# Reordered attention-side scheduling, and the feed-forward weight preparation split into per-matrix loads, absolute sums, totals and ternary quantisation

A Trainium2 kernel in raw Bass, reviewed for correctness before it was run.

## The reference

~~~python
import numpy as np
import jax
import jax.numpy as jnp
def _softmax(x, axis=-1):
    return jax.nn.softmax(x, axis=axis)
def _gelu(x):
    return jax.nn.gelu(x, approximate=True)
def _silu(x):
    return jax.nn.silu(x)
def _sigmoid(x):
    return jax.nn.sigmoid(x)
def _layernorm(x, axis=-1, eps=1e-05):
    m = jnp.mean(x, axis=axis, keepdims=True)
    v = jnp.var(x, axis=axis, keepdims=True)
    return (x - m) / jnp.sqrt(v + eps)
def _scatter_add(tgt, idx, src, axis=0):
    return tgt.at[idx].add(src)
def _segment_sum(src, seg, n):
    return jax.ops.segment_sum(src, seg, n)
kernel_name = 'mk_flamingo_gated_d1_seqx_r4_8085e8'
def setup_inputs(seed: int=0):
    np.random.seed(seed)
    _w = jnp.asarray
    def _rec_inputs():
        import jax
        import jax.numpy as jnp
        _rk = jax.random.key(seed)
        x = -0.0003929 + 0.9999 * jax.random.normal(jax.random.fold_in(_rk, 1), (32, 100, 512), jnp.float32)
        _lenS = 100 - jax.random.randint(jax.random.fold_in(_rk, 7), (32,), 0, max(1, 100 // 4) + 1, jnp.int32)
        _lenS2 = 361 - jax.random.randint(jax.random.fold_in(_rk, 8), (32,), 0, max(1, 361 // 4) + 1, jnp.int32)
        _ctx_1024P = jax.random.normal(jax.random.fold_in(_rk, 11), (32, 16, 256), jnp.float32)
        _ctx_1024c = jax.random.dirichlet(jax.random.fold_in(_rk, 511), 0.3 * jnp.ones((16,), jnp.float32), (32, 361))
        _ctx_1024t = jnp.einsum('bsk,bkd->bsd', _ctx_1024c, _ctx_1024P)
        _ctx_1024t = _ctx_1024t * jax.lax.rsqrt(jnp.mean(jnp.square(_ctx_1024t)) + 1e-12) * 0.953939
        ctx_1024 = 0.000227908 + 0.99994 * (_ctx_1024t + 0.3 * jax.random.normal(jax.random.fold_in(_rk, 611), (32, 361, 256), jnp.float32))
        _g = jax.random.normal(jax.random.fold_in(_rk, 9001), (2, 1), jnp.float32)
        _g = jnp.sign(_g) * jnp.maximum(jnp.abs(_g), 1.0) + (_g == 0) * 1.0
        g_xattn = _g[0]
        g_ffn = _g[1]
        return (x, ctx_1024, g_xattn, g_ffn)
    x, ctx_1024, g_xattn, g_ffn = _rec_inputs()
    def _L0_xattn_setup():
        import jax, jax.numpy as jnp
        import numpy as np
        EPS = 1e-05
        def rmsnorm(x, g, eps=EPS):
            var = jnp.mean(jnp.square(x), axis=-1, keepdims=True)
            return x * jax.lax.rsqrt(var + eps) * g
        key = jax.random.key(seed)
        ks = jax.random.split(key, 8)
        B, Sq, Skv = (2, 1024, 128)
        dim, cdim, H, D = (512, 256, 16, 128)
        inner = H * D
        s = lambda f: 1.0 / np.sqrt(f)
        return {'hidden_states': jax.random.normal(ks[0], (B, Sq, dim), jnp.float32), 'encoder_hidden_states': jax.random.normal(ks[1], (B, Skv, cdim), jnp.float32), 'Wq': jax.random.normal(ks[2], (dim, inner), jnp.float32) * s(dim), 'Wk': jax.random.normal(ks[3], (cdim, inner), jnp.float32) * s(cdim), 'Wv': jax.random.normal(ks[4], (cdim, inner), jnp.float32) * s(cdim), 'Wo': jax.random.normal(ks[5], (inner, dim), jnp.float32) * s(inner), 'gq': jnp.ones((D,), jnp.float32), 'gk': jnp.ones((D,), jnp.float32)}
    _L0_xattn_all = _L0_xattn_setup()
    _L0_xattn_in = {k: v for k, v in _L0_xattn_all.items() if k in ('Wq', 'Wk', 'Wv', 'Wo', 'gq', 'gk')}
    del _L0_xattn_all
    def _L0_ffn_setup():
        import jax, jax.numpy as jnp
        import numpy as np
        EPS = 1e-05
        def _weight_quant(w):
            scale = jnp.clip(jnp.mean(jnp.abs(w)), EPS, None)
            wq = jnp.clip(jnp.round(w / scale), -1.0, 1.0) * scale
            return w + jax.lax.stop_gradient(wq - w)
        def _act_quant(x):
            scale = 127.0 / jnp.clip(jnp.max(jnp.abs(x), axis=-1, keepdims=True), EPS, None)
            xq = jnp.clip(jnp.round(x * scale), -128.0, 127.0) / scale
            return x + jax.lax.stop_gradient(xq - x)
        def _bitlinear(x, w):
            return jnp.einsum('...i,oi->...o', _act_quant(x), _weight_quant(w))
        key = jax.random.key(seed)
        k1, k2, k3, k4 = jax.random.split(key, 4)
        d_model, d_ffn = (512, 2048)
        B, S = (4, 512)
        x = jax.random.normal(k1, (B, S, d_model), dtype=jnp.float32)
        w_gate = jax.random.normal(k2, (d_ffn, d_model), dtype=jnp.float32) * d_model ** (-0.5)
        w_up = jax.random.normal(k3, (d_ffn, d_model), dtype=jnp.float32) * d_model ** (-0.5)
        w_down = jax.random.normal(k4, (d_model, d_ffn), dtype=jnp.float32) * d_ffn ** (-0.5)
        return {'x': x, 'w_gate': w_gate, 'w_up': w_up, 'w_down': w_down}
    _L0_ffn_all = _L0_ffn_setup()
    _L0_ffn_in = {k: v for k, v in _L0_ffn_all.items() if k in ('w_gate', 'w_up', 'w_down')}
    del _L0_ffn_all
    return {'x': x, 'ctx_1024': ctx_1024, 'g_xattn': g_xattn, 'g_ffn': g_ffn, 'L0_xattn_Wq': _L0_xattn_in['Wq'], 'L0_xattn_Wk': _L0_xattn_in['Wk'], 'L0_xattn_Wv': _L0_xattn_in['Wv'], 'L0_xattn_Wo': _L0_xattn_in['Wo'], 'L0_xattn_gq': _L0_xattn_in['gq'], 'L0_xattn_gk': _L0_xattn_in['gk'], 'L0_ffn_w_gate': _L0_ffn_in['w_gate'], 'L0_ffn_w_up': _L0_ffn_in['w_up'], 'L0_ffn_w_down': _L0_ffn_in['w_down']}
def reference(x, ctx_1024, g_xattn, g_ffn, L0_xattn_Wq, L0_xattn_Wk, L0_xattn_Wv, L0_xattn_Wo, L0_xattn_gq, L0_xattn_gk, L0_ffn_w_gate, L0_ffn_w_up, L0_ffn_w_down):
    import jax
    import jax.numpy as jnp
    def _L0_xattn_ref(hidden_states, encoder_hidden_states, Wq, Wk, Wv, Wo, gq, gk):
        import jax, jax.numpy as jnp
        import numpy as np
        EPS = 1e-05
        def rmsnorm(x, g, eps=EPS):
            var = jnp.mean(jnp.square(x), axis=-1, keepdims=True)
            return x * jax.lax.rsqrt(var + eps) * g
        B, Sq, _ = hidden_states.shape
        Skv = encoder_hidden_states.shape[1]
        D = gq.shape[0]
        H = Wq.shape[1] // D
        scale = 1.0 / np.sqrt(D)
        q = (hidden_states @ Wq).reshape(B, Sq, H, D)
        k = (encoder_hidden_states @ Wk).reshape(B, Skv, H, D)
        v = (encoder_hidden_states @ Wv).reshape(B, Skv, H, D)
        q = rmsnorm(q, gq)
        k = rmsnorm(k, gk)
        scores = jnp.einsum('bqhd,bkhd->bhqk', q, k) * scale
        attn = jax.nn.softmax(scores, axis=-1)
        out = jnp.einsum('bhqk,bkhd->bqhd', attn, v)
        out = out.reshape(B, Sq, H * D)
        return out @ Wo
    def _L0_ffn_ref(x, w_gate, w_up, w_down):
        import jax, jax.numpy as jnp
        import numpy as np
        EPS = 1e-05
        def _weight_quant(w):
            scale = jnp.clip(jnp.mean(jnp.abs(w)), EPS, None)
            wq = jnp.clip(jnp.round(w / scale), -1.0, 1.0) * scale
            return w + jax.lax.stop_gradient(wq - w)
        def _act_quant(x):
            scale = 127.0 / jnp.clip(jnp.max(jnp.abs(x), axis=-1, keepdims=True), EPS, None)
            xq = jnp.clip(jnp.round(x * scale), -128.0, 127.0) / scale
            return x + jax.lax.stop_gradient(xq - x)
        def _bitlinear(x, w):
            return jnp.einsum('...i,oi->...o', _act_quant(x), _weight_quant(w))
        gate = _bitlinear(x, w_gate)
        up = _bitlinear(x, w_up)
        return _bitlinear(jax.nn.silu(gate) * up, w_down)
    x = x + jnp.tanh(g_xattn[0]) * _L0_xattn_ref(_layernorm(x, axis=-1), ctx_1024, L0_xattn_Wq, L0_xattn_Wk, L0_xattn_Wv, L0_xattn_Wo, L0_xattn_gq, L0_xattn_gk)
    x = x + jnp.tanh(g_ffn[0]) * _L0_ffn_ref(_layernorm(x, axis=-1), L0_ffn_w_gate, L0_ffn_w_up, L0_ffn_w_down)
    return x
_drawn_inputs = setup_inputs
def setup_inputs(seed=0):
    import zlib
    import numpy as np
    out = dict(_drawn_inputs(seed))
    spreads = {'L0_xattn_gq': (1.0, 0.2), 'L0_xattn_gk': (1.0, 0.569)}
    factors = {}
    for name, (base, spread) in spreads.items():
        noise = np.random.default_rng([zlib.crc32(name.encode()), seed]).standard_normal(out[name].shape)
        drawn = base * np.exp(spread * noise) if base else spread * noise
        out[name] = jnp.asarray(drawn.astype(out[name].dtype))
    for name, factor in factors.items():
        out[name] = (out[name] * factor).astype(out[name].dtype)
    return out
~~~

## The kernel before

This version passed the check below.

Parts that the change does not touch are left out, as marked.

~~~python
import concourse.bass as bass
from concourse import mybir
from contextlib import ExitStack
F32 = mybir.dt.float32
BF16 = mybir.dt.bfloat16
ALU = mybir.AluOpType
ACT = mybir.ActivationFunctionType
AX_X = mybir.AxisListType.X
EPS = 1e-5
ROUND = 1.5 * 2.0 ** 23
QMAX = 127.0
def started(value):
    return not isinstance(value, int) or value > 0
def product(pe, out, w_hi, w_lo, m_hi, m_lo, first, last):
    pe.matmul(out, w_hi, m_hi, start=first, stop=False)
    pe.matmul(out, w_hi, m_lo, start=False, stop=False)
    return pe.matmul(out, w_lo, m_hi, start=False, stop=last)
def attention_block(nc, x, ctx, g_xattn, wq, wk, wv, wo, gq, gk, x1):
    B, SQ, DM = x.shape
    _, SK, DC = ctx.shape
    D = gq.shape[0]
    INNER = wq.shape[1]
    H = INNER // D
    P = 128
    PAIRS = B // 2
    QT = 2 * SQ
    G = 4
    NG = H // G
    UNITS = 2 * NG
    CM = DM // P
    CC = DC // P
    KVT = -(-SK // P)
    KV = [min(P, SK - t * P) for t in range(KVT)]
    SKP = SK + SK % 2
    NT = DM // P
# ... lines 36 to 53 left out
    AT_FIRST = {k: n for n, k in enumerate(first_uses)}
    AT_LOOP = {k: n for n, k in enumerate(shared_uses(True))}
    AT_LAST = {k: n for n, k in enumerate(shared_uses(False))}
    USES = len(AT_LOOP)
# ... lines 58 to 72 left out
    with ExitStack() as stack:
        def sb(name, shape, dt):
            return stack.enter_context(nc.sbuf_tensor(name, shape, dt))
        def sem(name):
            return stack.enter_context(nc.semaphore(name))
# ... lines 78 to 110 left out
        def bank(name):
            return stack.enter_context(nc.psum_tensor(name, [P, 512], F32))
# ... lines 113 to 141 left out
        PER = INNER // DM
# ... lines 143 to 149 left out
        def _(sp):
# ... lines 151 to 163 left out
            def store(i, b):
                sp.wait_ge(shared_free, use(i, ("yt", b))[0] + 1)
                sp.dma_start(x1[bass.ds((i * 2 + b) * SQ, SQ), :], xres[:, b, :]).then_inc(x1_out[b], 16)
            for b in range(2):
                load_ctx(0, b)
                load_x(0, b, xin, x_in)
            for n, (src, hi, lo) in enumerate(pieces):
                if n >= 2:
                    sp.wait_ge(w_lo_done, n - 1)
                sp.dma_start(staged(n, hi), src).then_inc(w_in[n % 2], 16)
            for b in range(2):
                load_x(0, b, xres, xres_in)
# ... lines 176 to 194 left out
        def _(eng):
# ... lines 196 to 220 left out
            def scores(i, u, h):
# ... lines 222 to 226 left out
                product(pe, score_ps[h % 2][0:SQ, 0:SK], qT_hi[:, h, qs], qT_lo[:, h, qs],
                        kT_hi[:, h, 0:SK], kT_lo[:, h, 0:SK], True, True).then_inc(scored, 1)
            def turn_probs(i, u, h):
                eng.wait_ge(prob_done, i * (UNITS * G) + (G * u + h + 1))
# ... lines 231 to 380 left out
        def _(eng):
# ... lines 382 to 396 left out
            def softmax_exp(i, u, h):
# ... lines 398 to 400 left out
                act.activation(prob[:, v % 2, h, 0:SK], score_ps[h % 2][0:SQ, 0:SK], ACT.Exp,
                               bias=nbias[:, col:col + 1], scale=qrs[:, v // 2 % 2, r:r + 1],
                               accum_out=den[:, col:col + 1]).then_inc(exp_done, 1)
            def normalise(i, u, h):
                col = G * (u % UNITS) + h
                eng.wait_ge(rden_done, i * (UNITS * G) + (G * u + h + 1))
# ... lines 407 to 431 left out
                eng.wait_ge(shared_done, n + 1)
                copy(oT_hi[:, hg * G + h, :], shared_ps[k][:, 0:QT]).then_inc(o_hi_done, 1)
            def side(i, u, h, last_pair):
                if u % 2 == 1:
                    heads_out_hi(i, u // 2, h)
                elif more_queries(u, last_pair):
                    queries_hi(i, u // 2 + 1, h)
            def pair(i, last_pair):
                for u in range(UNITS):
                    ahead1, ahead2, ahead3 = (u + k < UNITS or not last_pair for k in (1, 2, 3))
                    if ahead1:
                        softmax_exp(i, u + 1, 0), softmax_exp(i, u + 1, 1)
                    mixed_hi(i, u, 0), mixed_hi(i, u, 1)
                    if ahead1:
                        softmax_exp(i, u + 1, 2), softmax_exp(i, u + 1, 3)
                        normalise(i, u + 1, 0), normalise(i, u + 1, 1)
                    if ahead3:
                        square_keys(i, u + 3, 0)
                    if ahead2:
                        turn_keys_hi(i, u + 2, 0), turn_keys_hi(i, u + 2, 1)
                    side(i, u, 0, last_pair)
                    if ahead1:
                        normalise(i, u + 1, 2), normalise(i, u + 1, 3)
                    if ahead3:
                        square_keys(i, u + 3, 1)
                    if ahead2:
                        turn_keys_hi(i, u + 2, 2), turn_keys_hi(i, u + 2, 3)
                    side(i, u, 1, last_pair)
                    if ahead3:
                        square_keys(i, u + 3, 2)
                    if ahead1:
                        turn_probs_hi(i, u + 1, 0), turn_probs_hi(i, u + 1, 1)
                    side(i, u, 2, last_pair), side(i, u, 3, last_pair)
                    if ahead1:
                        turn_probs_hi(i, u + 1, 2), turn_probs_hi(i, u + 1, 3)
                    if not last_pair and u == UNITS - 5:
                        turn_ctx_hi(i, 0)
                    if not last_pair and u == UNITS - 3:
                        turn_ctx_hi(i, 1), turn_x_hi(i, 0), turn_x_hi(i, 1)
            eng.wait_ge(small_in, 48)
            act.activation(gate[:, :], g_row[:, 2:3], ACT.Tanh).then_inc(gate_ready, 1)
            turn_ctx_hi(-1, 0), turn_ctx_hi(-1, 1), turn_x_hi(-1, 0), turn_x_hi(-1, 1)
            for n, (src, hi, lo) in enumerate(pieces):
                eng.wait_ge(w_in[n % 2], 16 * (n // 2 + 1))
                copy(hi, staged(n, hi)).then_inc(w_hi_done, 1)
            eng.wait_ge(gqk_ready, 1)
# ... lines 478 to 497 left out
        def _(eng):
# ... lines 499 to 501 left out
            def sum_keys(i, u, t):
# ... lines 503 to 505 left out
                dve.tensor_reduce(kss[0:KV[t], k, :], ksq[0:KV[t], k, :].rearrange("p (h d) -> p h d", h=G),
                                  AX_X, ALU.add).then_inc(kss_done, 1)
            def scale_keys(i, u, t):
                n = i * (UNITS * KVT) + (KVT * u + t)
# ... lines 510 to 512 left out
                dve.tensor_tensor(khat[0:KV[t], u % 2, t, :].rearrange("p (h d) -> p h d", h=G),
                                  keys_ps[k][0:KV[t], :].rearrange("p (h d) -> p h d", h=G),
                                  rs, ALU.mult).then_inc(khat_done, 1)
            def turn_keys_lo(i, u, h):
                eng.wait_ge(turn_hi, key_turn(i, u, h) + 1)
                low(kT_lo[:, h, 0:SK], turn_ps[h % 2][:, 0:SK], kT_hi[:, h, 0:SK]).then_inc(turn_lo, 1)
            def turn_probs_lo(i, u, h):
                eng.wait_ge(turn_hi, prob_turn(i, u, h) + 1)
                cols = slice(h * SQ, (h + 1) * SQ)
                low(pT_lo[:, :, cols], turn_ps[h % 2][:, 0:KVT * SQ].rearrange("p (t q) -> p t q", t=KVT),
                    pT_hi[:, :, cols]).then_inc(turn_lo, 1)
            def row_max(i, u, h):
                v = u % UNITS
# ... lines 526 to 529 left out
                dve.tensor_reduce(nmax[:, col:col + 1], score_ps[h % 2][0:SQ, 0:SK], AX_X, ALU.max,
                                  negate=True).then_inc(nmax_done, 1)
                eng.wait_ge(nmax_done, n)
                dve.tensor_tensor(nbias[:, col:col + 1], nmax[:, col:col + 1], qrs[:, v // 2 % 2, r:r + 1],
                                  ALU.mult).then_inc(nbias_done, 1)
            def row_sum(i, u, h):
                col = G * (u % UNITS) + h
                eng.wait_ge(exp_done, i * (UNITS * G) + (G * u + h + 1))
                dve.reciprocal(rden[:, col:col + 1], den[:, col:col + 1]).then_inc(rden_done, 1)
            def mixed_lo(i, u, c):
                n, k = use(i, ("u", u, c))
                eng.wait_ge(u_hi_done, i * (UNITS * CC) + (u * CC + c + 1))
                cols = slice((u % 2) * SQ, (u % 2 + 1) * SQ)
                low(uT_lo[:, c, :, cols], shared_ps[k][:, 0:G * SQ].rearrange("p (h q) -> p h q", h=G),
                    uT_hi[:, c, :, cols]).then_inc(shared_free, 1)
            def turn_ctx_lo(i, b):
                for c in range(CC):
                    n, k = use(i, ("ctx", b, c))
                    eng.wait_ge(ctxT_hi_done, ((i + 1) * 2 + b) * CC + c + 1)
                    low(ctxT_lo[:, b, c, 0:SK], shared_ps[k][:, 0:SK],
                        ctxT_hi[:, b, c, 0:SK]).then_inc(shared_free, 1)
            def turn_x_lo(i, b):
                n, k = use(i, ("x", b))
                eng.wait_ge(xT_hi_done, (i + 1) * 2 + b + 1)
                cols = slice(b * SQ, (b + 1) * SQ)
                low(xT_lo[:, :, cols], shared_ps[k][:, 0:CM * SQ].rearrange("p (c q) -> p c q", c=CM),
                    xT_hi[:, :, cols]).then_inc(shared_free, 1)
            def x_stats(i, b):
                eng.wait_ge(x_in[b], (i + 2) * 16)
                dve.bn_stats(ln_st[:, b, :], xin[:, b, :]).then_inc(ln_st_done, 1)
                eng.wait_ge(ln_st_done, (i + 1) * 2 + b + 1)
                eng.sem_inc(dve_passed, 1)
                dve.bn_aggr(ln_mv[:, b, :], ln_st[:, b, :]).then_inc(ln_mv_done, 1)
            def layernorm(i, b):
                eng.wait_ge(ln_rstd_done, (i + 1) * 2 + b + 1)
                dve.tensor_scalar(xin[:, b, :], xin[:, b, :], ln_mv[:, b, 0:1], ln_rstd[:, b:b + 1],
                                  ALU.subtract, ALU.mult).then_inc(xhat_ready, 1)
            def queries_lo(i, hg, h):
                n, k = use(i, ("q", hg, h))
# ... lines 569 to 572 left out
            def query_squares_out(i, hg):
                n, k = use(i, ("qss", hg))
                eng.wait_ge(shared_done, n + 1)
                dve.tensor_scalar(qvar[:, :], shared_ps[k][0:SQ, 0:2 * G], D * EPS, None,
                                  ALU.add).then_inc(shared_free, 1)
            def heads_out_lo(i, hg, h):
                n, k = use(i, ("o", hg, h))
# ... lines 580 to 582 left out
            def residual(i):
# ... lines 584 to 587 left out
                for b in range(2):
                    n, k = use(i, ("yt", b))
                    eng.wait_ge(shared_done, n + 1)
                    eng.wait_ge(xres_in[b], i * 16 + 16)
                    dve.scalar_tensor_tensor(out=xres[:, b, :], in0=shared_ps[k][0:SQ, :], scalar=gate[0:SQ, 0:1],
                                             in1=xres[:, b, :], op0=ALU.mult,
                                             op1=ALU.add).then_inc(shared_free, 1)
            def side(i, u, h, last_pair):
                if u % 2 == 1:
# ... lines 597 to 599 left out
            def pair(i, last_pair):
                for u in range(UNITS):
# ... lines 602 to 610 left out
                    if ahead3:
                        sum_keys(i, u + 3, 0)
                    if ahead1:
                        row_sum(i, u + 1, 2), row_sum(i, u + 1, 3)
                    if ahead2:
                        turn_keys_lo(i, u + 2, 0), turn_keys_lo(i, u + 2, 1)
                    side(i, u, 0, last_pair)
                    if ahead3:
                        scale_keys(i, u + 3, 0)
                        sum_keys(i, u + 3, 1)
                    if ahead2:
                        turn_keys_lo(i, u + 2, 2), turn_keys_lo(i, u + 2, 3)
                    side(i, u, 1, last_pair)
                    if ahead3:
                        scale_keys(i, u + 3, 1)
                        sum_keys(i, u + 3, 2)
                    if ahead1:
                        turn_probs_lo(i, u + 1, 0), turn_probs_lo(i, u + 1, 1)
                    side(i, u, 2, last_pair), side(i, u, 3, last_pair)
                    if ahead1:
                        turn_probs_lo(i, u + 1, 2), turn_probs_lo(i, u + 1, 3)
                    if u % 2 == 0 and more_queries(u, last_pair):
                        query_squares_out(i, u // 2 + 1)
                    if not last_pair and u in (3, 4):
                        layernorm(i, u - 3)
                    if not last_pair and u in (2, 3):
                        x_stats(i, u - 2)
                    if not last_pair and u == UNITS - 5:
                        turn_ctx_lo(i, 0)
                    if not last_pair and u == UNITS - 3:
                        turn_ctx_lo(i, 1), turn_x_lo(i, 0), turn_x_lo(i, 1)
                residual(i)
            x_stats(-1, 0), x_stats(-1, 1)
            layernorm(-1, 0), layernorm(-1, 1)
            eng.wait_ge(small_in, 48)
            dve.tensor_tensor(gqk[:, :], g_row[:, 0:1], g_row[:, 1:2], ALU.mult).then_inc(gqk_ready, 1)
            turn_ctx_lo(-1, 0), turn_ctx_lo(-1, 1), turn_x_lo(-1, 0), turn_x_lo(-1, 1)
            for n, (src, hi, lo) in enumerate(pieces):
                eng.wait_ge(w_hi_done, n + 1)
                low(lo, staged(n, hi), hi).then_inc(w_lo_done, 1)
            eng.wait_ge(gqk_ready, 1)
            eng.wait_ge(gate_ready, 1)
            for u in range(UNITS, UNITS + 3):
                for t in range(KVT):
                    sum_keys(-1, u, t)
                    if (u, t) != (UNITS + 2, KVT - 1):
# ... lines 657 to 675 left out
        def _(eng):
            pool = nc.gpsimd
            def key_scale(i, u, t):
# ... lines 679 to 682 left out
                pool.tensor_scalar(kvar[0:KV[t], k, :], kss[0:KV[t], k, :], 1.0 / D, EPS,
                                   ALU.mult, ALU.add).then_inc(kvar_done, 1)
                eng.wait_ge(kvar_done, n + 1)
                pool.tensor_tensor(krs[0:KV[t], k, :], kvar[0:KV[t], k, :], minus_half[0:KV[t], 0:G],
# ... lines 687 to 691 left out
            def deviation(i, b):
# ... lines 693 to 695 left out
                pool.tensor_scalar(ln_var[:, b:b + 1], ln_mv[:, b, 1:2], EPS, None,
                                   ALU.add).then_inc(ln_var_done, 1)
                eng.wait_ge(ln_var_done, n)
                pool.tensor_tensor(ln_rstd[:, b:b + 1], ln_var[:, b:b + 1], minus_half[0:SQ, 0:1],
                                   ALU.pow).then_inc(ln_rstd_done, 1)
            def split_ctx(i, b, t):
# ... lines 702 to 707 left out
                raw = ctx_raw[0:KV[t], b, t, :]
                pool.tensor_copy(nat_hi[0:KV[t], b, t, :], raw).then_inc(nat_hi_done, 1)
                eng.wait_ge(nat_hi_done, ((i + 1) * 2 + b) * KVT + t + 1)
                pool.tensor_tensor(nat_lo[0:KV[t], b, t, :], raw, nat_hi[0:KV[t], b, t, :],
# ... lines 712 to 724 left out
            pool.memset(ident[:, :], 0.0).then_inc(ident_zero, 1)
            pool.memset(ones[:, :], 1.0).then_inc(consts_ready, 1)
            pool.memset(minus_half[:, :], -0.5).then_inc(consts_ready, 1)
            pool.memset(prob[:, :, :, SK:KVT * P], 0.0).then_inc(consts_ready, 1)
# ... lines 729 to 744 left out
def ffn_block(nc, x1, g_ffn, w_gate, w_up, w_down, out):
    TOK, DM = x1.shape
    F = w_gate.shape[0]
    P = 128
    TILES = TOK // P
    CM, FT = DM // P, F // P
    CH = 512
    FC = F // CH
    OB = CH // P
    AC = 4
    WIDE = FT * DM
    assert TOK % P == 0 and TILES % 2 == 1 and TILES > 3
    TURNS = (TILES - 3) // 2
    with ExitStack() as stack:
        def sb(name, shape, dt):
            return stack.enter_context(nc.sbuf_tensor(name, shape, dt))
        def sem(name):
            return stack.enter_context(nc.semaphore(name))
# ... lines 763 to 765 left out
        flat = [r[:, :, :].rearrange("p t n -> p (t n)") for r in raw]
        ident, ones = sb("ident2", [P, P], F32), sb("ones2", [P, P], F32)
        minus_half = sb("minus_half2", [P, 1], F32)
        gate = sb("gate2", [P, 2], F32)
        asum = sb("asum", [P, 3 * AC], F32)
        wtot, wscale, winv = sb("wtot", [P, 3], F32), sb("wscale", [P, 3], F32), sb("winv", [P, 3], F32)
        gdown = sb("gdown", [P, 1], F32)
        xin, xres = sb("xin2", [P, 2, DM], F32), sb("xres2", [P, 2, DM], F32)
        xq = sb("xq", [P, DM], F32)
        xqT = sb("xqT", [P, 2, CM, P], BF16)
        st, mv, var, rstd = sb("st", [P, 6], F32), sb("mv", [P, 2], F32), sb("var", [P, 1], F32), sb("rstd", [P, 1], F32)
        xmax, xstep, xinv = sb("xmax", [P, 1], F32), sb("xstep", [P, 1], F32), sb("xinv", [P, 1], F32)
        gus = sb("gus", [P, 2, 2], F32)
        sil = sb("sil", [P, 2, CH], F32)
        hid = sb("hid", [P, 2, F], F32)
        hmaxs, hmax, hinv = sb("hmaxs", [P, FC], F32), sb("hmax", [P, 1], F32), sb("hinv", [P, 1], F32)
        hstep, ds = sb("hstep", [P, 1], F32), sb("down_scale", [P, 2], F32)
        hT = sb("hT", [P, FT, P], BF16)
        def bank(name):
            return stack.enter_context(nc.psum_tensor(name, [P, CH], F32))
        gate_ps, up_ps = [bank(f"gate_ps{n}") for n in range(2)], [bank(f"up_ps{n}") for n in range(2)]
        turn_ps = [bank(f"turn2_ps{n}") for n in range(2)]
        x_ps, down_ps = bank("x_ps"), bank("down_ps")
        small_in, gate_ready, consts_ready, ident_zero = (
            sem(n) for n in ("small2_in", "gate2_ready", "consts2_ready", "ident2_zero"))
        pool_passed, dve_passed = sem("pool2_passed"), sem("dve2_passed")
        w_in = [sem(f"wf_in{n}") for n in range(3)]
        abs_done, total_done, wscale_done, winv_done, gdown_done = (
            sem(n) for n in ("abs_done", "total_done", "wscale_done", "winv_done", "gdown_done"))
        clipped, tern, w_turned, w_ready = sem("clipped"), sem("tern"), sem("w_turned"), sem("w_ready")
        xin_in, xres_in, out_done = ([sem(f"{n}{k}") for k in range(2)] for n in ("xin2_in", "xres2_in", "out_done"))
        st_done, mv_done, var_done, rstd_done, xhat_done = (
            sem(n) for n in ("st_done", "mv_done", "var_done", "rstd_done", "xhat2_done"))
        xmax_done, xstep_done, xinv_done, gus_done, xq_done, xq_turned, xqT_done = (
            sem(n) for n in ("xmax_done", "xstep_done", "xinv_done", "gus_done", "xq_done", "xq_turned", "xqT_done"))
        gate_done, up_done, sil_done, hid_done = (sem(n) for n in ("gate_done", "up_done", "sil_done", "hid_done"))
        hmaxs_done, hmax_done, hstep_done, hinv_done, ds_done, hq_done = (
            sem(n) for n in ("hmaxs_done", "hmax_done", "hstep_done", "hinv_done", "ds_done", "hq_done"))
        h_turned, hT_done, down_done, res_done = (sem(n) for n in ("h_turned", "hT_done", "down_done", "res_done"))
        def steps(eng, step):
            with eng.Fori(0, TURNS) as j:
                for s in range(2):
                    step(j * 2 + s, s, True, True)
            for t in range(2 * TURNS, TILES):
                step(t, t % 2, t + 1 < TILES, t + 2 < TILES)
        block = stack.enter_context(nc.Block())
        @block.sync
        def _(sp):
            sp.dma_start(gate[:, 0:1], g_ffn.partition_broadcast(P)).then_inc(small_in, 16)
            for w, src in enumerate((w_gate, w_up, w_down)):
                sp.dma_start(raw[w][:, :, :], src.rearrange("(t p) n -> p t n", p=P)).then_inc(w_in[w], 16)
            def load(t, s, dst, done):
                sp.dma_start(dst[:, s, :], x1[bass.ds(t * P, P), :]).then_inc(done[s], 16)
            def step(t, s, ahead1, ahead2):
                if ahead2 and not (isinstance(t, int) and t + 3 >= TILES):
                    sp.wait_ge(xq_done, t + 2)
                    load(t + 3, 1 - s, xin, xin_in)
                sp.wait_ge(res_done, t + 2)
                sp.dma_start(out[bass.ds(t * P, P), :], xres[:, s, :]).then_inc(out_done[s], 16)
                if ahead2:
                    sp.wait_ge(out_done[s], (t - s) * 8 + 16)
                    load(t + 2, s, xres, xres_in)
            for t in range(2):
                load(t, t, xin, xin_in), load(t, t, xres, xres_in)
            sp.wait_ge(xq_done, 1)
            load(2, 0, xin, xin_in)
            steps(sp, step)
            sp.wait_ge(out_done[0], (TILES + 1) // 2 * 16)
            sp.wait_ge(out_done[1], TILES // 2 * 16)
        @block.gpsimd
        def _(eng):
            pool = nc.gpsimd
            pool.memset(ident[:, :], 0.0).then_inc(ident_zero, 1)
            pool.memset(ones[:, :], 1.0).then_inc(consts_ready, 1)
            pool.memset(minus_half[:, :], -0.5).then_inc(consts_ready, 1)
            eng.wait_ge(ident_zero, 1)
            pool.affine_select(out=ident[:, :], in_=ident[:, :], compare_op=ALU.not_equal, fill=1.0, base=0,
                               pattern=[[-1, P]], channel_multiplier=1).then_inc(consts_ready, 1)
            eng.wait_ge(consts_ready, 3)
            def deviation(t):
                eng.wait_ge(mv_done, t + 1)
                eng.sem_inc(pool_passed, 1)
                pool.tensor_scalar(var[:, :], mv[:, 1:2], EPS, None, ALU.add).then_inc(var_done, 1)
                eng.wait_ge(var_done, t + 1)
                pool.tensor_tensor(rstd[:, :], var[:, :], minus_half[:, :], ALU.pow).then_inc(rstd_done, 1)
            def step(t, s, ahead1, ahead2):
                if ahead2 and not (isinstance(t, int) and t + 3 >= TILES):
                    deviation(t + 3)
            deviation(0), deviation(1), deviation(2)
            steps(eng, step)
        @block.tensor
        def _(eng):
            pe = nc.tensor
            eng.wait_ge(consts_ready, 3)
            eng.wait_ge(abs_done, 3 * AC)
            pe.matmul(down_ps[:, 0:3 * AC], ones[:, :], asum[:, :], start=True, stop=True).then_inc(total_done, 1)
            n = 0
            for w in range(3):
                eng.wait_ge(tern, w + 1)
                for a in range(CM if w < 2 else FT):
                    for o in range(0, FT if w < 2 else CM, OB):
                        if started(n - 1):
                            eng.wait_ge(w_ready, n - 1)
                        for k in range(OB):
                            last = pe.transpose(turn_ps[n % 2][:, k * P:(k + 1) * P],
                                                raw[w][:, o + k, a * P:(a + 1) * P], ident[:, :])
                        last.then_inc(w_turned, 1)
                        n += 1
            def turn_x(t, s):
                eng.wait_ge(xq_done, t + 1)
                if started(t):
                    eng.wait_ge(xqT_done, t)
                for c in range(CM):
                    last = pe.transpose(x_ps[:, c * P:(c + 1) * P], xq[:, c * P:(c + 1) * P], ident[:, :])
                last.then_inc(xq_turned, 1)
            def gate_up(t, s):
                eng.wait_ge(xqT_done, t + 1)
                for f in range(FC):
                    for w, ps, free, done in ((gT, gate_ps, sil_done, gate_done), (uT, up_ps, hid_done, up_done)):
                        if started(t * FC + (f - 1)):
                            eng.wait_ge(free, t * FC + (f - 1))
                        for c in range(CM):
                            last = pe.matmul(ps[f % 2][:, :], xqT[:, s, c, :], w[:, c, f * CH:(f + 1) * CH],
                                             start=c == 0, stop=c == CM - 1)
                        last.then_inc(done, 1)
# ... lines 891 to 899 left out
            def down(t, s):
                eng.wait_ge(res_done, t + 1)
                for f in range(FT):
                    if f % OB == 0:
                        eng.wait_ge(hT_done, t * (FT // OB) + (f // OB + 1))
                    last = pe.matmul(down_ps[:, :], hT[:, f, :], dT[:, f, :], start=f == 0, stop=f == FT - 1)
                last.then_inc(down_done, 1)
            def step(t, s, ahead1, ahead2):
                if ahead1:
                    gate_up(t + 1, 1 - s)
                if ahead2:
                    turn_x(t + 2, s)
                turn_hidden(t, s)
                down(t, s)
            turn_x(0, 0)
            eng.wait_ge(w_ready, 3 * WIDE // CH)
            gate_up(0, 0)
            turn_x(1, 1)
            steps(eng, step)
        @block.scalar
        def _(eng):
            act = nc.scalar
            eng.wait_ge(small_in, 16)
            act.activation(gate[:, 1:2], gate[:, 0:1], ACT.Tanh).then_inc(gate_ready, 1)
            piece = WIDE // AC
            for w in range(3):
                eng.wait_ge(w_in[w], 16)
                for a in range(AC):
                    k = w * AC + a
                    if started(k - 1):
                        eng.wait_ge(abs_done, k - 1)
                    act.activation(hid[:, k % 2, 0:piece], flat[w][:, a * piece:(a + 1) * piece], ACT.Abs,
                                   accum_out=asum[:, k:k + 1]).then_inc(abs_done, 1)
            n = 0
            for w in range(3):
                for a in range(CM if w < 2 else FT):
                    for o in range(0, FT if w < 2 else CM, OB):
                        eng.wait_ge(w_turned, n + 1)
                        dst = (gT, uT, dT)[w][:, a, o * P:(o + OB) * P]
                        act.activation(dst, turn_ps[n % 2][:, :], ACT.Copy, bias=-ROUND).then_inc(w_ready, 1)
                        n += 1
            def turn_x(t, s):
                eng.wait_ge(xq_turned, t + 1)
                act.activation(xqT[:, s, :, :], x_ps[:, :].rearrange("p (c q) -> p c q", c=CM), ACT.Copy,
                               bias=-ROUND).then_inc(xqT_done, 1)
            def gate_up(t, s):
                eng.wait_ge(gus_done, t + 1)
                for f in range(FC):
                    eng.wait_ge(gate_done, t * FC + (f + 1))
                    if started(t * FC + (f - 1)):
                        eng.wait_ge(hid_done, t * FC + (f - 1))
                    act.activation(sil[:, f % 2, :], gate_ps[f % 2][:, :], ACT.Silu,
                                   scale=gus[:, s, 0:1]).then_inc(sil_done, 1)
            def turn_hidden(t, s):
                for o in range(FT // OB):
                    eng.wait_ge(h_turned, t * (FT // OB) + (o + 1))
                    act.activation(hT[:, o * OB:(o + 1) * OB, :],
                                   turn_ps[o % 2][:, :].rearrange("p (c q) -> p c q", c=OB), ACT.Copy,
                                   bias=-ROUND).then_inc(hT_done, 1)
            def step(t, s, ahead1, ahead2):
                if ahead1:
                    gate_up(t + 1, 1 - s)
# ... lines 962 to 969 left out
        def _(eng):
            dve = nc.vector
            def x_stats(t, s):
                eng.wait_ge(xin_in[s], (t - s) * 8 + 16)
                dve.bn_stats(st[:, :], xin[:, s, :]).then_inc(st_done, 1)
                eng.wait_ge(st_done, t + 1)
                eng.sem_inc(dve_passed, 1)
                dve.bn_aggr(mv[:, :], st[:, :]).then_inc(mv_done, 1)
            def x_quant(t, s):
                eng.wait_ge(rstd_done, t + 1)
                dve.tensor_scalar(xin[:, s, :], xin[:, s, :], mv[:, 0:1], rstd[:, 0:1],
                                  ALU.subtract, ALU.mult).then_inc(xhat_done, 1)
                eng.wait_ge(xhat_done, t + 1)
                dve.tensor_reduce(xmax[:, :], xin[:, s, :], AX_X, ALU.max,
                                  apply_absolute_value=True).then_inc(xmax_done, 1)
                eng.wait_ge(xmax_done, t + 1)
                dve.tensor_scalar(xstep[:, :], xmax[:, :], EPS, 1.0 / QMAX, ALU.max, ALU.mult).then_inc(xstep_done, 1)
                eng.wait_ge(xstep_done, t + 1)
                dve.reciprocal(xinv[:, :], xstep[:, :]).then_inc(xinv_done, 1)
                dve.tensor_scalar(gus[:, s, :], wscale[:, 0:2], xstep[:, 0:1], None, ALU.mult).then_inc(gus_done, 1)
                eng.wait_ge(xinv_done, t + 1)
                if started(t):
                    eng.wait_ge(xq_turned, t)
                dve.tensor_scalar(xq[:, :], xin[:, s, :], xinv[:, 0:1], ROUND, ALU.mult, ALU.add).then_inc(xq_done, 1)
            def hidden(t, s):
                eng.wait_ge(gus_done, t + 1)
                for f in range(FC):
# ... lines 997 to 999 left out
                    dve.scalar_tensor_tensor(out=hid[:, s, cols], in0=up_ps[f % 2][:, :], scalar=gus[:, s, 1:2],
                                             in1=sil[:, f % 2, :], op0=ALU.mult, op1=ALU.mult).then_inc(hid_done, 1)
                    eng.wait_ge(hid_done, t * FC + (f + 1))
                    dve.tensor_reduce(hmaxs[:, f:f + 1], hid[:, s, cols], AX_X, ALU.max,
                                      apply_absolute_value=True).then_inc(hmaxs_done, 1)
            def hidden_quant(t, s):
                eng.wait_ge(hmaxs_done, (t + 1) * FC)
                dve.tensor_reduce(hmax[:, :], hmaxs[:, :], AX_X, ALU.max).then_inc(hmax_done, 1)
                eng.wait_ge(hmax_done, t + 1)
                dve.tensor_scalar(hstep[:, :], hmax[:, :], EPS, 1.0 / QMAX, ALU.max, ALU.mult).then_inc(hstep_done, 1)
                eng.wait_ge(hstep_done, t + 1)
                dve.reciprocal(hinv[:, :], hstep[:, :]).then_inc(hinv_done, 1)
                dve.tensor_scalar(ds[:, s:s + 1], hstep[:, :], gdown[:, 0:1], None, ALU.mult).then_inc(ds_done, 1)
                eng.wait_ge(hinv_done, t + 1)
                dve.tensor_scalar(hid[:, s, :], hid[:, s, :], hinv[:, 0:1], ROUND,
                                  ALU.mult, ALU.add).then_inc(hq_done, 1)
            def residual(t, s):
                eng.wait_ge(down_done, t + 1)
                eng.wait_ge(ds_done, t + 1)
                eng.wait_ge(xres_in[s], (t - s) * 8 + 16)
                dve.scalar_tensor_tensor(out=xres[:, s, :], in0=down_ps[:, :], scalar=ds[:, s:s + 1],
                                         in1=xres[:, s, :], op0=ALU.mult, op1=ALU.add).then_inc(res_done, 1)
            def step(t, s, ahead1, ahead2):
                if ahead2:
                    x_quant(t + 2, s)
                if ahead2 and not (isinstance(t, int) and t + 3 >= TILES):
                    x_stats(t + 3, 1 - s)
                if ahead1:
                    hidden(t + 1, 1 - s)
                    hidden_quant(t + 1, 1 - s)
                residual(t, s)
            x_stats(0, 0)
            eng.wait_ge(total_done, 1)
            dve.tensor_reduce(wtot[:, :], down_ps[:, 0:3 * AC].rearrange("p (w a) -> p w a", w=3), AX_X,
                              ALU.add).then_inc(res_done, 1)
            eng.wait_ge(res_done, 1)
            dve.tensor_scalar(wscale[:, :], wtot[:, :], 1.0 / (F * DM), EPS, ALU.mult, ALU.max).then_inc(wscale_done, 1)
            eng.wait_ge(wscale_done, 1)
            dve.reciprocal(winv[:, :], wscale[:, :]).then_inc(winv_done, 1)
            eng.wait_ge(gate_ready, 1)
            dve.tensor_scalar(gdown[:, :], wscale[:, 2:3], gate[:, 1:2], None, ALU.mult).then_inc(gdown_done, 1)
            eng.wait_ge(winv_done, 1)
            for w in range(3):
                dve.tensor_scalar(flat[w], flat[w], winv[:, w:w + 1], -1.0, ALU.mult, ALU.max).then_inc(clipped, 1)
                eng.wait_ge(clipped, w + 1)
                dve.tensor_scalar(flat[w], flat[w], 1.0, ROUND, ALU.min, ALU.add).then_inc(tern, 1)
            x_quant(0, 0)
            x_stats(1, 1)
            x_quant(1, 1)
            eng.wait_ge(gdown_done, 1)
            hidden(0, 0)
            hidden_quant(0, 0)
            x_stats(2, 0)
            steps(eng, step)
def build(nc, x, ctx, g_xattn, g_ffn, wq, wk, wv, wo, gq, gk, w_gate, w_up, w_down, out):
    B, SQ, DM = x.shape
    x1 = nc.dram_tensor("x1_rows", [B * SQ, DM], F32, kind="Internal").ap()
    attention_block(nc, x, ctx, g_xattn, wq, wk, wv, wo, gq, gk, x1)
    ffn_block(nc, x1, g_ffn, w_gate, w_up, w_down, out.rearrange("b s d -> (b s) d"))
_INS = ["x", "ctx_1024", "g_xattn", "g_ffn", "L0_xattn_Wq", "L0_xattn_Wk", "L0_xattn_Wv", "L0_xattn_Wo",
        "L0_xattn_gq", "L0_xattn_gk", "L0_ffn_w_gate", "L0_ffn_w_up", "L0_ffn_w_down"]
def kernel(**inputs):
    import numpy as np
# ... lines 1063 to 1066 left out
    for name in _INS:
        a = np.ascontiguousarray(inputs[name])
        arrays[f"in_{name}"] = a
        args.append(nc.dram_tensor(f"in_{name}", a.shape, mybir.dt.from_np(a.dtype), kind="ExternalInput").ap())
    out = nc.dram_tensor("out", inputs["x"].shape, F32, kind="ExternalOutput").ap()
# ... lines 1072 to 1075 left out
~~~

## The change

The change shortens the start of the feed-forward block. Weights arrive in halves, and each matrix gets its own absolute sum, total, scale and ternary rounding, so the gate matrix can be transposed while the down matrix is still being loaded. The first activation tiles load right after the gate matrix, and their statistics and quantisation fill the gaps on the vector engine. In the steady loop and in the attention block, work that is not urgent (`normalise`, `x_stats`, `layernorm`) moves behind work that other engines await.

~~~diff
--- before.py
+++ after.py
@@ -443,21 +443,22 @@
                         softmax_exp(i, u + 1, 0), softmax_exp(i, u + 1, 1)
                     mixed_hi(i, u, 0), mixed_hi(i, u, 1)
                     if ahead1:
                         softmax_exp(i, u + 1, 2), softmax_exp(i, u + 1, 3)
-                        normalise(i, u + 1, 0), normalise(i, u + 1, 1)
                     if ahead3:
                         square_keys(i, u + 3, 0)
                     if ahead2:
                         turn_keys_hi(i, u + 2, 0), turn_keys_hi(i, u + 2, 1)
                     side(i, u, 0, last_pair)
                     if ahead1:
-                        normalise(i, u + 1, 2), normalise(i, u + 1, 3)
+                        normalise(i, u + 1, 0), normalise(i, u + 1, 1)
                     if ahead3:
                         square_keys(i, u + 3, 1)
                     if ahead2:
                         turn_keys_hi(i, u + 2, 2), turn_keys_hi(i, u + 2, 3)
                     side(i, u, 1, last_pair)
+                    if ahead1:
+                        normalise(i, u + 1, 2), normalise(i, u + 1, 3)
                     if ahead3:
                         square_keys(i, u + 3, 2)
                     if ahead1:
                         turn_probs_hi(i, u + 1, 0), turn_probs_hi(i, u + 1, 1)
@@ -630,16 +631,16 @@
                     if ahead1:
                         turn_probs_lo(i, u + 1, 2), turn_probs_lo(i, u + 1, 3)
                     if u % 2 == 0 and more_queries(u, last_pair):
                         query_squares_out(i, u // 2 + 1)
+                    if not last_pair and u == UNITS - 5:
+                        turn_ctx_lo(i, 0)
+                    if not last_pair and u == UNITS - 3:
+                        turn_ctx_lo(i, 1), turn_x_lo(i, 0), turn_x_lo(i, 1)
                     if not last_pair and u in (3, 4):
                         layernorm(i, u - 3)
                     if not last_pair and u in (2, 3):
                         x_stats(i, u - 2)
-                    if not last_pair and u == UNITS - 5:
-                        turn_ctx_lo(i, 0)
-                    if not last_pair and u == UNITS - 3:
-                        turn_ctx_lo(i, 1), turn_x_lo(i, 0), turn_x_lo(i, 1)
                 residual(i)
             x_stats(-1, 0), x_stats(-1, 1)
             layernorm(-1, 0), layernorm(-1, 1)
             eng.wait_ge(small_in, 48)
@@ -788,11 +789,11 @@
         x_ps, down_ps = bank("x_ps"), bank("down_ps")
         small_in, gate_ready, consts_ready, ident_zero = (
             sem(n) for n in ("small2_in", "gate2_ready", "consts2_ready", "ident2_zero"))
         pool_passed, dve_passed = sem("pool2_passed"), sem("dve2_passed")
-        w_in = [sem(f"wf_in{n}") for n in range(3)]
-        abs_done, total_done, wscale_done, winv_done, gdown_done = (
-            sem(n) for n in ("abs_done", "total_done", "wscale_done", "winv_done", "gdown_done"))
+        w_in = [sem(f"wf_in{n}") for n in range(6)]
+        abs_done, total_done, wtot_done, wscale_done, winv_done, gdown_done = (
+            sem(n) for n in ("abs_done", "total_done", "wtot_done", "wscale_done", "winv_done", "gdown_done"))
         clipped, tern, w_turned, w_ready = sem("clipped"), sem("tern"), sem("w_turned"), sem("w_ready")
         xin_in, xres_in, out_done = ([sem(f"{n}{k}") for k in range(2)] for n in ("xin2_in", "xres2_in", "out_done"))
         st_done, mv_done, var_done, rstd_done, xhat_done = (
             sem(n) for n in ("st_done", "mv_done", "var_done", "rstd_done", "xhat2_done"))
@@ -811,10 +812,8 @@
         block = stack.enter_context(nc.Block())
         @block.sync
         def _(sp):
             sp.dma_start(gate[:, 0:1], g_ffn.partition_broadcast(P)).then_inc(small_in, 16)
-            for w, src in enumerate((w_gate, w_up, w_down)):
-                sp.dma_start(raw[w][:, :, :], src.rearrange("(t p) n -> p t n", p=P)).then_inc(w_in[w], 16)
             def load(t, s, dst, done):
                 sp.dma_start(dst[:, s, :], x1[bass.ds(t * P, P), :]).then_inc(done[s], 16)
             def step(t, s, ahead1, ahead2):
                 if ahead2 and not (isinstance(t, int) and t + 3 >= TILES):
@@ -824,10 +823,17 @@
                 sp.dma_start(out[bass.ds(t * P, P), :], xres[:, s, :]).then_inc(out_done[s], 16)
                 if ahead2:
                     sp.wait_ge(out_done[s], (t - s) * 8 + 16)
                     load(t + 2, s, xres, xres_in)
-            for t in range(2):
-                load(t, t, xin, xin_in), load(t, t, xres, xres_in)
+            for w, src in enumerate((w_gate, w_up, w_down)):
+                tiles = src.rearrange("(t p) n -> p t n", p=P)
+                half = raw[w].shape[1] // 2
+                for a in range(2):
+                    rows = slice(a * half, (a + 1) * half)
+                    sp.dma_start(raw[w][:, rows, :], tiles[:, rows, :]).then_inc(w_in[2 * w + a], 16)
+                if w == 0:
+                    for t in range(2):
+                        load(t, t, xin, xin_in), load(t, t, xres, xres_in)
             sp.wait_ge(xq_done, 1)
             load(2, 0, xin, xin_in)
             steps(sp, step)
             sp.wait_ge(out_done[0], (TILES + 1) // 2 * 16)
@@ -856,12 +862,17 @@
         @block.tensor
         def _(eng):
             pe = nc.tensor
             eng.wait_ge(consts_ready, 3)
-            eng.wait_ge(abs_done, 3 * AC)
-            pe.matmul(down_ps[:, 0:3 * AC], ones[:, :], asum[:, :], start=True, stop=True).then_inc(total_done, 1)
+            def total(w):
+                cols = slice(w * AC, (w + 1) * AC)
+                eng.wait_ge(abs_done, (w + 1) * AC)
+                pe.matmul(down_ps[:, cols], ones[:, :], asum[:, cols], start=True, stop=True).then_inc(total_done, 1)
+            total(0), total(1)
             n = 0
             for w in range(3):
+                if w == 1:
+                    total(2)
                 eng.wait_ge(tern, w + 1)
                 for a in range(CM if w < 2 else FT):
                     for o in range(0, FT if w < 2 else CM, OB):
                         if started(n - 1):
@@ -921,18 +932,22 @@
             act = nc.scalar
             eng.wait_ge(small_in, 16)
             act.activation(gate[:, 1:2], gate[:, 0:1], ACT.Tanh).then_inc(gate_ready, 1)
             piece = WIDE // AC
-            for w in range(3):
-                eng.wait_ge(w_in[w], 16)
+            def abs_sums(w):
                 for a in range(AC):
                     k = w * AC + a
+                    if a % (AC // 2) == 0:
+                        eng.wait_ge(w_in[2 * w + a // (AC // 2)], 16)
                     if started(k - 1):
                         eng.wait_ge(abs_done, k - 1)
                     act.activation(hid[:, k % 2, 0:piece], flat[w][:, a * piece:(a + 1) * piece], ACT.Abs,
                                    accum_out=asum[:, k:k + 1]).then_inc(abs_done, 1)
+            abs_sums(0), abs_sums(1)
             n = 0
             for w in range(3):
+                if w == 1:
+                    abs_sums(2)
                 for a in range(CM if w < 2 else FT):
                     for o in range(0, FT if w < 2 else CM, OB):
                         eng.wait_ge(w_turned, n + 1)
                         dst = (gT, uT, dT)[w][:, a, o * P:(o + OB) * P]
@@ -1021,31 +1036,39 @@
                                          in1=xres[:, s, :], op0=ALU.mult, op1=ALU.add).then_inc(res_done, 1)
             def step(t, s, ahead1, ahead2):
                 if ahead2:
                     x_quant(t + 2, s)
-                if ahead2 and not (isinstance(t, int) and t + 3 >= TILES):
-                    x_stats(t + 3, 1 - s)
                 if ahead1:
                     hidden(t + 1, 1 - s)
                     hidden_quant(t + 1, 1 - s)
+                if ahead2 and not (isinstance(t, int) and t + 3 >= TILES):
+                    x_stats(t + 3, 1 - s)
                 residual(t, s)
+            def ternary(w):
+                one = slice(w, w + 1)
+                eng.wait_ge(total_done, w + 1)
+                dve.tensor_reduce(wtot[:, one], down_ps[:, w * AC:(w + 1) * AC], AX_X,
+                                  ALU.add).then_inc(res_done if w == 2 else wtot_done, 1)
+                if w == 2:
+                    eng.wait_ge(res_done, 1)
+                else:
+                    eng.wait_ge(wtot_done, w + 1)
+                dve.tensor_scalar(wscale[:, one], wtot[:, one], 1.0 / (F * DM), EPS,
+                                  ALU.mult, ALU.max).then_inc(wscale_done, 1)
+                eng.wait_ge(wscale_done, w + 1)
+                dve.reciprocal(winv[:, one], wscale[:, one]).then_inc(winv_done, 1)
+                eng.wait_ge(winv_done, w + 1)
+                dve.tensor_scalar(flat[w], flat[w], winv[:, one], -1.0, ALU.mult, ALU.max).then_inc(clipped, 1)
+                eng.wait_ge(clipped, w + 1)
+                dve.tensor_scalar(flat[w], flat[w], 1.0, ROUND, ALU.min, ALU.add).then_inc(tern, 1)
+            ternary(0)
             x_stats(0, 0)
-            eng.wait_ge(total_done, 1)
-            dve.tensor_reduce(wtot[:, :], down_ps[:, 0:3 * AC].rearrange("p (w a) -> p w a", w=3), AX_X,
-                              ALU.add).then_inc(res_done, 1)
-            eng.wait_ge(res_done, 1)
-            dve.tensor_scalar(wscale[:, :], wtot[:, :], 1.0 / (F * DM), EPS, ALU.mult, ALU.max).then_inc(wscale_done, 1)
-            eng.wait_ge(wscale_done, 1)
-            dve.reciprocal(winv[:, :], wscale[:, :]).then_inc(winv_done, 1)
+            ternary(1)
+            x_quant(0, 0)
+            x_stats(1, 1)
+            ternary(2)
             eng.wait_ge(gate_ready, 1)
             dve.tensor_scalar(gdown[:, :], wscale[:, 2:3], gate[:, 1:2], None, ALU.mult).then_inc(gdown_done, 1)
-            eng.wait_ge(winv_done, 1)
-            for w in range(3):
-                dve.tensor_scalar(flat[w], flat[w], winv[:, w:w + 1], -1.0, ALU.mult, ALU.max).then_inc(clipped, 1)
-                eng.wait_ge(clipped, w + 1)
-                dve.tensor_scalar(flat[w], flat[w], 1.0, ROUND, ALU.min, ALU.add).then_inc(tern, 1)
-            x_quant(0, 0)
-            x_stats(1, 1)
             x_quant(1, 1)
             eng.wait_ge(gdown_done, 1)
             hidden(0, 0)
             hidden_quant(0, 0)
~~~

## The check

The check is the build for the chip, then a run in the instruction-level simulator with its race detector on. The run must end, and the outputs must be finite and agree with the reference within bounds. The ways it can end:

A. it passes
B. a data race: two accesses to the same memory (SBUF, PSUM or DRAM) that nothing orders, a PSUM bank conflict among them
C. a semaphore race: a wait that different increments can meet, or an increment or clear that is not ordered with a wait and can change what the wait sees
D. deadlock or hang: instructions wait on each other for ever, whether the build finds the cycle, the simulator stops, or the run times out
E. NaN or inf turns up in an output or on the way
F. wrong values: finite, but they differ from the reference by more than the check allows
G. a read of memory that was never written or still holds another tile's data, or an access out of bounds
H. the build refuses the kernel: no space, an operand or instruction that the hardware rules do not allow, or a check of the builder such as low-precision accumulation
I. the chip stops the program with an error

## The review, before the run

**Least trusted: `down_ps` during weight preparation.** The old code did one matmul over 12 columns, then one reduce. Now `total(w)` writes `down_ps[:, cols]` three times, and `ternary(w)` reads `down_ps[:, w * AC:(w + 1) * AC]` three times, all in one 2 KiB bank.

- Each read follows its own write through `eng.wait_ge(total_done, w + 1)`. The reverse direction is open.
- `total(0), total(1)` run back to back on the tensor engine. `total(1)` waits only for `abs_done` >= 8. Those increments come from the scalar engine, whose `abs_sums(1)` waits on `w_in[2]`, `w_in[3]` and its own `abs_done`. Nothing there waits for the vector engine, so the write of columns 4:8 is unordered with the read of columns 0:4.
- `total(2)` follows the `w == 0` transposes, which waited for `tern` >= 1. That covers the read in `ternary(0)`, not the one in `ternary(1)`. Columns 8:12 may therefore be written while columns 4:8 are read.
- No bytes overlap. The Trainium skill's page "PSUM — Partial Sum Buffer" says a tensor-engine write and a vector-engine access to one bank and quadrant collide even at disjoint columns, and that the guard belongs on the bank. All 128 partitions are touched on both sides.
- In likely timing, the reduces finish microseconds before the next total. A detector judging by ordering would still report them. A wait on `wtot_done` before `total(1)` and `total(2)` would close both.

**PSUM contents: safe.** Each total is a single matmul with `start=True`. It clears bits and not data, as with the four transposes already packed in one `turn_ps` bank.

**Counts: safe.**
- `abs_done` reaches 12, `total_done` 3 and `wtot_done` 2.
- `res_done` is still 1 after preparation, so `down` (t + 1) and the store (t + 2) keep their meaning.
- Each of the six `w_in` semaphores gets one DMA. Halves are 8 of 16 rows, or 2 of 4 for the down matrix. Pieces 0–1 and 2–3 match `2 * w + a // (AC // 2)`.

**Buffers: safe.**
- Scalar writes to `asum` columns are disjoint from those the tensor engine reads.
- `hid` is scratch until `abs_done` 12. `hidden(0, 0)` comes after `ternary(2)`, which waits for `total_done` 3.
- `x_quant(0, 0)` reads `wscale[:, 0:2]` after `wscale_done` >= 2. `gdown` reads column 2 after >= 3.
- `flat[w]` is overwritten only after its absolute sums were totalled.

**Deadlock in the feed-forward block: none found.** The scalar engine's 16 gate evacuations need `w_turned`, which needs `tern` 1 and hence `total_done` 1. `abs_sums(2)` follows, then `total(2)`. `x_quant(1, 1)` waits for `xq_turned` 1, but sits after `ternary(2)`, so the tensor engine can reach `turn_x(0, 0)`.

**Loop move of `x_stats`: safe.** `x_quant(t + 2)` has already waited on `rstd_done` and `xhat_done`, which frees `st` and `mv`. The consumers are `deviation(t + 3)` and the next step's `x_quant`.

**Attention reordering: probably safe.**
- `normalise(0, 1)` still precedes `turn_keys_hi` 2 and 3. Those must drain both turn banks before probability turns 0 and 1.
- `normalise(2, 3)` still precedes `turn_probs_hi` 0 and 1.
- At `u == 3`, `turn_ctx_lo(i, 0)` now precedes `x_stats(i, 1)`. This would hang only if GpSimd ran `deviation(i, 1)` before work that `turn_ctx_lo(i, 0)` waits for. That order is not shown, so a small chance remains.

**Numerics and build: safe.** The sums, scales and rounding are unchanged. Four more semaphores fit, and the new slices are ordinary.

Chances: A 0.27, B 0.61, C 0.02, D 0.06, E 0.01, F 0.01, G 0.01, H 0.01, I 0.00.

Forecast: B.

## The result

The version failed with a data race.

~~~text
PsumBankConflict: PSUM bank conflict (core 0): PE WRITE(down_ps) and the earlier DVE READ(down_ps) both use PSUM bank 7, partitions 0-31, and nothing orders them: the earlier instruction is DVE instruction #4462 and engine PE is only synchronized with DVE instructions through #4461. Two engines may not access one 2048-byte PSUM bank within the same 32-partition quadrant at the same time, reads included and whether or not their bytes overlap (here partitions 0-127 on DVE and 0-127 on PE): the bank is one single-ported RAM per partition and the hardware does not arbitrate. On trn2 the NEFF runs to completion and NRT reports TRAINIUM_NC_ERROR_TYPE_PSUM_COLLISION (NRT_EXEC_COMPLETED_WITH_ERR, code 1004), a colliding read can return corrupted data and a colliding Activation or DVE write is mostly dropped; measured for every pairing of a PE write, an Activation read or write and a DVE read or write in one block, clean across quadrants and across banks. Order the two with a semaphore wait, or put them on different banks. (neuron-cc's scheduler fences such pairs, in a pass concourse does not run; Tile serializes the accesses to each PSUM bank.)
Prior Instruction I-7562 : DVE TensorReduce wait:S[total_done]>=1 out=[dt.float32@wtot_set:[[3, 128], [1, 1]]] in=[dt.float32@down_ps_set:[[512, 128], [1, 4]]] op=AluOpType.add axis=AxisListType.X  update:S[wtot_done]++1
Current Instruction I-6545 :  PE Matmult wait:S[abs_done]>=8 out=[dt.float32@down_ps_set+4:[[512, 128], [1, 4]]] in=[dt.float32@asum_set+4:[[12, 128], [1, 4]], dt.float32@ones2_set:[[128, 128], [1, 128]]] start_tensor_calc=True stop_tensor_calc=True tile_size=(128, 128) tile_position=(0, 0)  update:S[total_done]++1
~~~

## The repair

A later version passed the same check. Against the failing version:

~~~diff
--- before.py
+++ after.py
@@ -860,18 +860,20 @@
             deviation(0), deviation(1), deviation(2)
             steps(eng, step)
         @block.tensor
         def _(eng):
             pe = nc.tensor
             eng.wait_ge(consts_ready, 3)
             def total(w):
                 cols = slice(w * AC, (w + 1) * AC)
                 eng.wait_ge(abs_done, (w + 1) * AC)
+                if w > 0:
+                    eng.wait_ge(wtot_done, w)
                 pe.matmul(down_ps[:, cols], ones[:, :], asum[:, cols], start=True, stop=True).then_inc(total_done, 1)
             total(0), total(1)
             n = 0
             for w in range(3):
                 if w == 1:
                     total(2)
                 eng.wait_ge(tern, w + 1)
                 for a in range(CM if w < 2 else FT):
                     for o in range(0, FT if w < 2 else CM, OB):
~~~

## Why

**The fault.** The change splits one total over 12 columns of `down_ps` into three. Each is written by the tensor engine and read by the vector engine:

- `pe.matmul(down_ps[:, cols], ones[:, :], asum[:, cols], start=True, stop=True).then_inc(total_done, 1)`
- `dve.tensor_reduce(wtot[:, one], down_ps[:, w * AC:(w + 1) * AC], AX_X, ...)`

All three column groups share one 2 KiB bank and all 128 partitions. `eng.wait_ge(total_done, w + 1)` puts each read after its own write. For the first two groups, nothing puts the next write after that read.

**How the message arises.**

- The prior instruction waits on `S[total_done]>=1`, reads 4 columns at `down_ps_set` and increments `wtot_done`. That is the reduce of `ternary(0)`.
- The current instruction waits on `S[abs_done]>=8` and writes 4 columns at `down_ps_set+4`. That is `total(1)`, since (1 + 1) * AC is 8.
- `total(0), total(1)` stand next to each other in the tensor stream, and the only wait between the two matmuls is the one on `abs_done`.
- `abs_done` is incremented by the scalar engine in `abs_sums`. Its waits there are on `w_in` and on `abs_done` itself, so no vector instruction of the feed-forward block stands behind the value 8.
- The tensor engine is therefore synchronised only through DVE #4461, while the reduce is #4462. The columns are disjoint, but the detector judges by bank and quadrant.

The old code had one matmul and one reduce. The next tensor write to `down_ps` was in `down`, behind `eng.wait_ge(res_done, t + 1)`, which that reduce satisfied.

**A second pair of the same kind.** `total(2)` writes the bank that the reduce of `ternary(1)` reads. Before `total(2)`, the tensor engine has waited for `tern` >= 1, which covers `ternary(0)` only. `abs_done` >= 12 leads back through the scalar engine to `w_in`, `w_turned` and, through the transposes, `tern` >= 1 again. The message names only the first pair; this one rests on reading the code.

**The repair.** The two lines `if w > 0:` and `eng.wait_ge(wtot_done, w)` remove both pairs.

- `total(1)` waits for `wtot_done` >= 1, which the reduce of `ternary(0)` raises. `total(2)` waits for 2, which the reduce of `ternary(1)` raises.
- The increment is attached to the reduce, so it marks the end of the PSUM read. This is real ordering and a cure, not a way to silence the check.
- `wtot_done` ends at exactly 2, because `ternary(2)` increments `res_done` instead. The first `down` stays guarded by that.
- No cycle appears. The reduce of `ternary(0)` needs `total(0)`, which precedes the new wait, and the reduce of `ternary(1)` needs `total(1)`, which precedes `total(2)`.

The repair touches nothing else, and the later version passed. The attention reordering, the six `w_in` semaphores, the split loads and the moved `x_stats` therefore had no part in the failure.

**Not settled.** No run shows whether the two accesses would overlap in time. The message calls the read the earlier one, so in that run the trouble was missing order. No run tried only the wait before `total(1)`.

## On a chip

Yes, if the two accesses met: the Trainium skill's page "PSUM — Partial Sum Buffer" says that a tensor-engine write and a vector-engine read in one bank and quadrant raise `PSUM_COLLISION` (status 1004) even at disjoint columns, and that the read mostly returns wrong data, which here could give a wrong weight scale. By the code, `total(1)` follows four more absolute sums of 2048 elements on the scalar engine, while the reduce covers four columns, so an overlap needs a late vector engine, or a tensor engine so late that both totals run back to back; that rests on the code, and no run on a chip is shown.

## The review in hindsight

The review named the cause and chose the right letter. The step that decided it was to take the read-then-write direction separately from the write-then-read one: "The reverse direction is open." It then traced `abs_done` back to the scalar engine and found that "Nothing there waits for the vector engine", which is the exact pair the tool reported.

It also did not let disjoint columns close the question, but applied the rule by bank and quadrant. It did not let likely timing close it either: "A detector judging by ordering would still report them." Its proposed wait on `wtot_done` before `total(1)` and `total(2)` is what the repair adds.

The doubt it kept about the attention order at `u == 3` concerned lines left out above. The later version keeps that order and passed, so the doubt did not come true. No real flaw in the argument shows.

## What to carry to other kernels

When one PSUM write and one read are split into several smaller pairs in the same bank, check both directions for every pair: each read after its write, and each next write after the previous read. Disjoint columns do not help, because the conflict is counted by 2 KiB bank and 32-partition quadrant. To see whether a wait gives the missing order, follow its semaphore back to the engine that increments it and ask whether the read itself stands behind that value; an earlier instruction of the reading engine, as `tern` >= 1 was for `total(2)`, is not enough.
